# A change to a kernel

A Trainium2 kernel in raw Bass. Each change is traced through the code before it is run; then its result is given, and at the end why.

## The inputs

From the reference program:

~~~python
kernel_name = 'mk_flamingo_gated_d2_seqx_r4_040c79'
~~~

The reference program's inputs, by name, type and shape:

~~~text
x: float32 [2, 1024, 256]
ctx_768: float32 [2, 154, 192]
g_xattn: float32 [2]
g_ffn: float32 [2]
L0_xattn_Wq: float32 [256, 1024]
L0_xattn_Wk: float32 [192, 1024]
L0_xattn_Wv: float32 [192, 1024]
L0_xattn_Wo: float32 [1024, 256]
L0_xattn_bo: float32 [256]
L0_ffn_W1: float32 [8, 256, 1024]
L0_ffn_b1: float32 [8, 1024]
L0_ffn_W2: float32 [8, 512, 256]
L0_ffn_b2: float32 [8, 256]
L0_ffn_Wr: float32 [256, 8]
L0_ffn_br: float32 [8]
L1_xattn_Wq: float32 [256, 1024]
L1_xattn_Wk: float32 [192, 1024]
L1_xattn_Wv: float32 [192, 1024]
L1_xattn_Wout: float32 [1024, 256]
L1_xattn_bout: float32 [256]
L1_ffn_cn_w1: float32 [256, 256]
L1_ffn_cn_b1: float32 [256]
L1_ffn_cn_w2: float32 [256, 128]
L1_ffn_cn_b2: float32 [128]
L1_ffn_cn_w3: float32 [128, 64]
L1_ffn_cn_b3: float32 [64]
L1_ffn_cn_w4: float32 [64, 1]
L1_ffn_cn_b4: float32 [1]
L1_ffn_gc_w1: float32 [256, 128]
L1_ffn_gc_b1: float32 [128]
L1_ffn_gc_w2: float32 [128, 64]
L1_ffn_gc_b2: float32 [64]
L1_ffn_gc_w3: float32 [64, 1]
L1_ffn_gc_b3: float32 [1]
L1_ffn_adaptive_range: float32 [1]
~~~

## The kernel

This version passes the check below. Parts that the changes do not touch are left out, as marked.

~~~python
from contextlib import ExitStack
import numpy as np
import concourse.bass as bass
from concourse import mybir
F32 = mybir.dt.float32
F32R = mybir.dt.float32r
U32 = mybir.dt.uint32
ALU = mybir.AluOpType
ACT = mybir.ActivationFunctionType
AX = mybir.AxisListType
P = 128
EPS = 1e-5
# ... lines 13 to 25 left out
def flamingo(nc, t_in, out):
    B, S, D = t_in["x"].shape
    T = B * S
    NT = T // P
    DK = D // P
    _, NKEY, DC = t_in["ctx_768"].shape
    CK = DC // 2
    KEYS = B * NKEY
    INNER = t_in["L0_xattn_Wq"].shape[1]
    NC = INNER // P
    E, _, H2 = t_in["L0_ffn_W1"].shape
    H = H2 // 2
    HK = H // P
# ... lines 39 to 43 left out
    STEPS = 4 * NT
    GROUPS = STEPS // 2
    PAIR = 2 * P
# ... lines 47 to 53 stand in the diff
        sems = {}
        def sem(name):
            if name not in sems:
                sems[name] = ctx.enter_context(nc.semaphore(name))
            return sems[name]
        banks = ctx.enter_context(nc.psum_tensor("banks", [P, 8, 512], F32))
        x = sb("x", [P, NT, D])
        ident = sb("ident", [P, P])
# ... lines 62 to 77 left out
        before = sb("before", [P, P])
        def split_parts(offset, **shapes):
            with ExitStack() as place:
                if offset:
                    place.enter_context(nc.sbuf_tensor("before_" + "_".join(shapes), [P, offset], F32))
                return [place.enter_context(nc.sbuf_tensor(n, shape, F32R)) for n, shape in shapes.items()]
        W1_SIZE = E * DK * H2
        K_low, Wo_low = split_parts(W1_SIZE - NC * (KEYS + D), K_low=[P, NC, KEYS], Wo_low=[P, NC, D])
# ... lines 86 to 88 left out
        curT_high, = split_parts(NT * D, curT_high=[P, NB, DK, BLK])
        cw1_high, cw1_low = split_parts(W1_SIZE - NC * (KEYS + D) - 2 * DK * 256, cw1_high=[P, DK, 256],
                                        cw1_low=[P, DK, 256])
# ... lines 92 to 99 stand in the diff
            def part(self, n, pattern="p n -> p n", rows=P, dt=F32, **dims):
                view = self.buffer[0:rows, self.at:self.at + n]
                self.at += n
                if dt != F32:
                    view = view.bitcast(dt)
                return view.rearrange(pattern, **dims) if dims else view
        A_SIZE = 2 * NC * 308 + 2 * NC * 3 * P + 6 * 640 + 4 * NC * P
        K_high, Wo_high, V_high, V_low, q_high, q_low, pT_low = split_parts(
# ... lines 108 to 113 stand in the diff
        probs = reg_a.part(2 * 640, "p (r n) -> p r n", r=2)
        normed = reg_a.part(2 * 640, "p (r n) -> p r n", r=2)
        probsT = reg_a.part(2 * 640, "p (r n) -> p r n", r=2)
        q = reg_a.part(2 * NC * P, "p (r c n) -> p r c n", r=2, c=NC)
        oT = reg_a.part(2 * NC * P, "p (r c n) -> p r c n", r=2, c=NC)
        ctx_rem = oT.rearrange("p r c n -> p (r c n)")[0:CK, 0:4 * P].rearrange("p (k b n) -> p k b n", k=2, b=2)
        ctx_rows = probsT.rearrange("p r n -> p (r n)")[:, 0:3 * DC].rearrange("p (r d) -> p r d", r=3)
        reg_a.at = NC * KEYS + NC * D + 2 * NC * 3 * P + 2 * NC * PAIR + 10 * PAIR
        probs1 = reg_a.part(2 * 640, "p (r j n) -> p r j n", r=2, j=2)
        probs_row = probs1.rearrange("p r j n -> p r (j n)")
# ... lines 124 to 131 stand in the diff
        h2T = reg_a.part(NB * BLK, "p (j n) -> p j n", j=NB)
        h3T = reg_a.part(NB * BLK, "p (j n) -> p j n", j=NB)
        twist = reg_a.part(4 * D * NB, "p (t d) -> p t d", d=D)
        Wo0_high, Wo0_low = split_parts(0, Wo0_high=[P, NC, D], Wo0_low=[P, NC, D])
        oT_high, oT_low = split_parts(0, oT_high=[P, NC, PAIR], oT_low=[P, NC, PAIR])
        pT_high, = split_parts(4 * INNER, pT_high=[P, 2, 5, PAIR])
        curT_low, = split_parts(NC * 2 * 2 * P, curT_low=[P, NB, DK, BLK])
        oT0_low, = split_parts(6 * INNER, oT0_low=[P, 2, NC, P])
        reg_b = Region("region_b", 8704)
        Wk = reg_b.part(2 * INNER, "p (k n) -> p k n", rows=CK, k=2)
        Wv = reg_b.part(2 * INNER, "p (k n) -> p k n", rows=CK, k=2)
        Wq = reg_b.part(DK * INNER, "p (k n) -> p k n", k=DK)
        Wo = reg_b.part(NC * D, "p (c n) -> p c n", c=NC)
# ... lines 145 to 157 stand in the diff
        numbered = reg_b.part(TOP * NT * SLOTS // 2, "p (q j) -> p q j", dt=F16, q=TOP * NT)
        in_tile = reg_b.part(TOP * NT * SLOTS, "p (q j) -> p q j", q=TOP * NT)
        reg_b.at = 6 * INNER + NC * D
        iota_s = reg_b.part(SLOTS)
        slot_start = reg_b.part(SLOTS)
# ... lines 163 to 168 stand in the diff
            at[0] += n
            return view.rearrange(pattern, **dims) if dims else view
        cur = late(NT * D, "p (t d) -> p t d", t=NT)
# ... lines 172 to 215 left out
        tiles_base = sb("tiles_base", [P, E])
        iota_e = sb("iota_e", [P, E])
        iota_t = sb("iota_t", [P, NT])
# ... lines 219 to 225 stand in the diff
        xn_rows = nc.dram_tensor("xn_rows", [T, D], F32, kind="Internal").ap()
        y_slots = nc.dram_tensor("y_slots", [SLOTS * P, D], F32, kind="Internal").ap()
        row_of = slot_part[:, 0].rearrange("p c t -> p (c t)")
# ... lines 229 to 234 left out
        o_ps = banks[:, 6, :]
        misc_ps = banks[:, 7, :]
        block = ctx.enter_context(nc.Block())
        def finals(eng, *names_counts):
            for name, count in names_counts:
                eng.wait_ge(sem(name), count)
        def load_keys_values(eng, layer):
            for w, dst, name in (("Wk", Wk, "wk_in"), ("Wv", Wv, "wv_in")):
                src = t_in[f"L{layer}_xattn_{w}"].rearrange("(k p) n -> p k n", p=CK)
                eng.dma_start(dst, src).then_inc(sem(name), 16)
        def load_attention(eng, layer):
            n = f"L{layer}_xattn_"
            eng.dma_start(Wq[:], t_in[n + "Wq"].rearrange("(k p) n -> p k n", p=P)).then_inc(sem("wq_in"), 16)
            wo, bo = ("Wo", "bo") if layer == 0 else ("Wout", "bout")
            eng.dma_start(Wo if layer == 0 else Wo1, t_in[n + wo].rearrange("(k p) n -> p k n", p=P)).then_inc(sem("wo_in"), 16)
            eng.dma_start(gated_bo[:], t_in[n + bo].partition_broadcast(P)).then_inc(sem("bo_in"), 16)
# ... lines 251 to 279 left out
        def dve_kv(dve, L, kinds):
            for n, (kind, a, half) in enumerate(kv_units()):
# ... lines 282 to 285 left out
                if kind == "k":
                    for i in range(2):
                        rows = slice(64 * i, 64 * i + 64)
# ... lines 289 to 295 left out
                else:
                    for j in range(L.hs):
                        rows = slice(L.rw * j, L.rw * (j + 1))
# ... lines 299 to 340 left out
        def act_kv1(act, L, kinds, chunks=range(NC)):
            for n, (kind, a, half) in enumerate(KV1_UNITS):
# ... lines 343 to 350 left out
                else:
                    act.wait_ge(sem("v_zero"), 1)
                    for j in range(2):
                        rows = remainder_rows(j)
# ... lines 355 to 357 left out
        def dve_kv1(dve, L, kinds, chunks=range(NC)):
            for n, (kind, a, half) in enumerate(KV1_UNITS):
# ... lines 360 to 363 left out
                if kind == "k":
                    last = dve.scalar_tensor_tensor(K_low[:, a, :], bank[:, 0:KEYS], L.scale, K_high[:, a, :].bitcast(F32),
                                                    ALU.mult, ALU.subtract)
                elif kind == "v":
                    part = slice(half * 4, half * 4 + 4)
                    last = dve.tensor_tensor(V_low[:, part, a, :], bank.rearrange("p (c n) -> p c n", c=4),
                                             V_high[:, part, a, :].bitcast(F32), ALU.subtract)
                else:
                    dve.wait_ge(sem("v_zero"), 1)
                    for j in range(2):
                        rows, part = remainder_rows(j), slice(half * 4 + j, half * 4 + 4, 2)
                        last = dve.tensor_tensor(V_low[rows, part, 2, :],
# ... lines 376 to 392 left out
        def pe_split(pe, o, left, right, start, stop):
            pe.matmul(o, left[0], right[0], start=start, stop=False)
            pe.matmul(o, left[0], right[1], start=False, stop=False)
            return pe.matmul(o, left[1], right[0], start=False, stop=stop)
# ... lines 397 to 421 left out
            mm.then_inc(sem("o_ps"), 1)
# ... lines 423 to 427 left out
        def pe_attention(pe, L):
# ... lines 429 to 441 left out
            def emit(i, first, last, before, batch, after):
                for r in range(2):
                    t = 2 * i + r
                    t_first, t_last = first and r == 0, last and r == 1
# ... lines 446 to 508 left out
        def pe_pair_q(pe, g):
            for u in range(2):
                cols = slice((2 * g + u) * P, (2 * g + u + 1) * P)
# ... lines 512 to 515 left out
        def pe_pair_scores(pe, n):
            g, rows = n // 2, slice(n % 2 * P, (n % 2 + 1) * P)
# ... lines 518 to 534 left out
        def pe_pair_out(pe, r, bank, chunks, groups_done):
            rows = slice(r * P, (r + 1) * P)
# ... lines 537 to 659 left out
        def pool_rstd(pool, t, n, which, count, slot=None):
            at = slice(t, t + n) if isinstance(t, int) else bass.ds(t, n)
# ... lines 662 to 669 left out
        def tile_of(buf, t):
            if isinstance(t, int):
                return buf[:, t, :]
            return buf[:, bass.ds(t, 1), :].rearrange("p a d -> p (a d)")
# ... lines 674 to 678 left out
        def mix(dve, t, r, c):
            if c == 0:
                dve.wait_ge(sem(f"gathered{r}"), 32 * (t // 2 + 1) if isinstance(t, int) else (t - r) * 16 + 32)
# ... lines 682 to 684 left out
            dve.scalar_tensor_tensor(tile_of(x, t), y_pair[:, r, c, :], column_of(w, t), tile_of(x, t),
                                     ALU.mult, ALU.add).then_inc(sem("mixed" if c else "mixed_first"), 1)
        def dve_attention(dve, L):
# ... lines 688 to 720 left out
            def evacuate_o(s, g, r):
                dve.wait_ge(sem("o_high"), s + 1)
# ... lines 723 to 728 stand in the diff
                    t_first, t_last = first and r == 0, last and r == 1
                    for g in range(4):
# ... lines 731 to 749 left out
                            dve_normalize(dve, t + 2, xn)
                        if g == 2 and not first:
# ... lines 752 to 758 stand in the diff
            evacuate_o(STEPS - 1, 3, 1)
            add_y(dve, L, NT - 1, 1, misc_ps[:, 0:D])
            last_stats(dve, L)
        def add_y(dve, L, t, r, y):
# ... lines 763 to 765 left out
            dve.scalar_tensor_tensor(tile_of(x, t), y, gates[:, L.index:L.index + 1],
                                     x_biased[:, r, :], ALU.mult, ALU.add).then_inc(sem("y_done"), 1)
# ... lines 768 to 774 left out
        def dve_pairs(dve):
# ... lines 776 to 785 left out
            def pair_q_rest(count, g):
                part = slice(2 * g, 2 * g + 2)
                dve.wait_ge(sem("q2_high"), count)
                dve.tensor_tensor(q_low[:, part, :], misc_ps.rearrange("p (u n) -> p u n", u=2),
                                  q_high[:, part, :].bitcast(F32), ALU.subtract).then_inc(sem("q2_sb"), 1)
            def pair_x_rest(count):
                dve.wait_ge(sem("xt2_high"), count)
                dve.tensor_tensor(xT_low[:], misc_ps.rearrange("p (k n) -> p k n", k=DK),
                                  xT_high[:].bitcast(F32), ALU.subtract).then_inc(sem("xt2_sb"), 1)
# ... lines 795 to 801 left out
            def probsT_rest(n, s):
                dve.wait_ge(sem("pt2_high"), s + 1)
                at = slice(n % 2 * P, (n % 2 + 1) * P)
# ... lines 805 to 814 left out
            for at, keys in ((0, KEYS), (KEYS, 2 * P)):
                last = dve.scalar_tensor_tensor(ctx_shifted[:, :, at:at + keys],
# ... lines 817 to 899 left out
        def act_attention(act, L):
# ... lines 901 to 903 left out
            def evacuate_probsT(s, parity):
                act.wait_ge(sem("pt_ps"), s + 1)
                act.copy(probsT[:, parity, 512:640], probsT_ps[:, 512:640]).then_inc(sem("pt_sb_act"), 1)
            def evacuate_q(t, r, half):
                act.wait_ge(sem("q_ps"), 2 * t + half + 1)
                act.copy(q[:, r, 4 * half:4 * half + 4, :],
                         misc_ps.rearrange("p (c n) -> p c n", c=4)).then_inc(sem("q_sb"), 1)
            def evacuate_o(s, g, r):
                act.wait_ge(sem("o_ps"), s + 1)
                act.copy(oT0_high[:, r, 2 * g:2 * g + 2, :],
                         o_ps[:, 0:2 * P].rearrange("p (u n) -> p u n", u=2)).then_inc(sem("o_high"), 1)
            def exponentials(g, s):
                act.wait_ge(sem("bias_ready"), s + 1)
                pr = probs[:, g % 2, :].rearrange("p (j n) -> p j n", j=L.hs)
                for j in range(L.hs):
                    u, i = j // 2, j % 2
                    e = act.activation(pr[:, j, 0:L.keys], scores[:, g % 2, u, i * L.keys:(i + 1) * L.keys], ACT.Exp,
                                       bias=negmax[:, g % 2, j:j + 1], accum_out=sums[:, g % 2, j:j + 1])
# ... lines 922 to 930 left out
            act.copy(Wo0_high[:], Wo[:]).then_inc(sem("Wo_high"), 1)
            def emit(i, first, last, before, batch, after):
                for r in range(2):
                    t = 2 * i + r
                    t_first, t_last = first and r == 0, last and r == 1
                    for g in range(4):
                        s = 4 * t + g
                        if not (t_last and g == 3) and not (t_first and g == 0):
                            act.wait_ge(sem("p_norm"), s)
                            exponentials((g + 1) % 4, s + 1)
                        if not (t_first and g == 0):
                            evacuate_probsT(s - 1, (g - 1) % 2)
                        if not t_last:
                            if g == 0:
                                evacuate_xT(t + 1, 1 - r)
                            if g == 1:
# ... lines 947 to 952 stand in the diff
            evacuate_probsT(STEPS - 1, 1)
            for n in range(2):
                evacuate_o(STEPS - 2 + n, 2 + n, 1)
        def act_pairs(act):
            s0 = STEPS
            def x_high(count):
                act.wait_ge(sem("xt2_ps"), count)
                act.copy(xT_high[:], misc_ps.rearrange("p (k n) -> p k n", k=DK)).then_inc(sem("xt2_high"), 1)
# ... lines 961 to 964 left out
            def probsT_high(n, s):
                act.wait_ge(sem("pt_ps"), s0 + s + 1)
                at = slice(n % 2 * P, (n % 2 + 1) * P)
# ... lines 968 to 973 left out
            def exponentials(n, s):
                act.wait_ge(sem("bias_ready"), s0 + s + 1)
                for u in range(2):
                    e = act.activation(probs1[:, n % 2, u, 12 * u:12 * u + KEYS], scores[:, n % 2, u, 0:KEYS], ACT.Exp,
                                       bias=negmax[:, n % 2, u:u + 1], accum_out=sums[:, n % 2, u:u + 1])
# ... lines 979 to 982 left out
            act.copy(Wq_high[:], Wq[:]).then_inc(sem("Wq_high"), 1)
# ... lines 984 to 991 left out
            act.copy(Wo_high[:], Wo1).then_inc(sem("Wo_high"), 1)
            def emit(i, first, last):
                for n in range(8):
                    s = 8 * i + n
                    if not (first and n == 0):
                        probsT_high((n - 1) % 8, s - 1)
                    if not (last and n == 7):
                        exponentials((n + 1) % 8, s + 1)
                    if n < 2:
                        pair_q_high(4 * i + n + 3, n + 2)
                    if n == 5 and not last:
                        x_high(i + 2)
                    if n > 5 and not last:
                        pair_q_high(4 * i + n - 1, n - 6)
                    if n % 2 == 0 and not (first and n in (0, 2)):
                        o_high((n // 2 - 2) % 4, 4 * i + n // 2 - 2)
# ... lines 1008 to 1037 left out
            def emit(i, first, last, before, batch, after):
                for r in range(2):
                    t = 2 * i + r
                    for g in range(4):
                        s = 4 * t + g
                        pool.wait_ge(sem("recip_ready"), s + 1)
                        if not (first and r == 0 and g < 2):
                            pool.wait_ge(sem("pt_ps"), s - 1)
                        pr = probs[:, g % 2, :].rearrange("p (j n) -> p j n", j=L.hs)
                        whole = normed[:, g % 2, 0:512].rearrange("p (j n) -> p j n", j=L.hs)
                        rest = normed[:, g % 2, 512:640].rearrange("p (j n) -> p j n", j=L.hs)
                        rc = recip[:, g % 2, 0:L.hs].unsqueeze(2)
                        split = L.chunks * P
                        pool.tensor_tensor(whole, pr[:, :, 0:split], rc.broadcast_to([P, L.hs, split]), ALU.mult)
                        pool.tensor_tensor(rest, pr[:, :, split:L.width], rc.broadcast_to([P, L.hs, L.rw]),
                                           ALU.mult).then_inc(sem("p_norm"), 1)
                        if first and r == 0 and g // 2 == 0:
                            pool.wait_ge(sem("Wo_high"), 1)
                            pool.wait_ge(sem("kv_ps"), KV0)
                            part = slice(g % 2 * NC // 2, (g % 2 + 1) * NC // 2)
                            pool.tensor_tensor(Wo0_low[:, part], Wo[:, part], Wo0_high[:, part].bitcast(F32),
                                               ALU.subtract).then_inc(sem("Wo_split"), 1)
                        if g == 3 and not first:
                            pool_rstd(pool, t - 2, 1, "out", t - 1, slot=r)
                        if g == 2:
                            x_and_bias(pool, 0, t, r, None if first else t - 1)
# ... lines 1064 to 1071 left out
        def pool_pairs(pool):
            t0, s0 = NT, STEPS
            def emit(i, first, last):
                for n in range(8):
                    s, t, r, g = 8 * i + n, 2 * i + n // 4, n // 4, n % 4
                    gathering = not isinstance(t, int) or t + 5 < NT
                    pool.wait_ge(sem("recip_ready"), s0 + s + 1)
                    if g == 1 and gathering:
                        pool.wait_ge(sem("slot_now_ready"), t + 6)
                    rc = recip[:, n % 2, 0:2].unsqueeze(2).broadcast_to([P, 2, 320])
                    pool.tensor_tensor(probs1[:, n % 2], probs1[:, n % 2], rc, ALU.mult).then_inc(sem("p_norm"), 1)
                    if first and n in (1, 2):
                        pool.wait_ge(sem("Wo_high"), 2)
                        part = slice((n - 1) * NC // 2, n * NC // 2)
                        pool.tensor_tensor(Wo_low[:, part], Wo1[:, part], Wo_high[:, part].bitcast(F32),
                                           ALU.subtract).then_inc(sem("Wo1_split"), 1)
                    if g == 0 and (not isinstance(t, int) or 1 <= t <= NT - 4):
                        pool_rstd(pool, t + 3, 1, "in", t + 4, slot=3 - r)
                    if g == 0 and gathering:
                        slots_now(pool, t + 5, 1 - r, t + 4)
                    if g == 1 and gathering:
                        gather(pool, t + 5, 1 - r)
                    if n in (5, 7):
                        x_and_bias(pool, t0, 2 * i + n // 2 - 2, n // 2 - 2, None if first else t0 + 2 * i + n // 2 - 3)
                    if n == 1 and not (first or is_body(i, 1)):
                        pool_rstd(pool, 2 * i - 3, 1, "out", OUT + 2 * i - 2, slot=1)
                    if n == 7 and not first:
                        pool_rstd(pool, 2 * i - 2, 1, "out", OUT + 2 * i - 1, slot=0)
# ... lines 1100 to 1106 left out
            pool.wait_ge(sem("cw1_high"), 1)
            pool.tensor_tensor(cw1_low[:], cw1, cw1_high[:].bitcast(F32), ALU.subtract).then_inc(sem("cw1_split"), 1)
            pool_rstd(pool, NT - 2, 2, "out", 2 * OUT)
# ... lines 1110 to 1115 stand in the diff
                    if n >= 4:
                        pe.wait_ge(sem("xet_sb"), n - 3)
                    for k in range(DK):
                        mm = pe.transpose(banks[:, n % 4, k * P:(k + 1) * P], xn_all[:, n, k * P:(k + 1) * P], ident[:])
# ... lines 1120 to 1139 left out
        def pool_routing(pool):
            pool.wait_ge(sem("in_tile_ready"), 1)
            for c in range(TOP):
                n = slice(c * NT, (c + 1) * NT)
                pool.tensor_tensor(numbered[:, n], in_tile[:, n], token_id.unsqueeze(2).broadcast_to([P, NT, SLOTS]),
                                   ALU.mult).then_inc(sem("numbered_ready"), 1)
        def dve_routing(dve):
# ... lines 1147 to 1153 left out
            for t in range(NT):
                dve.tensor_scalar(xn_all[:, t, :], x[:, t, :], mean_var[:, t, 0:1], rstd[:, t:t + 1],
                                  ALU.subtract, ALU.mult).then_inc(sem("xe_ready"), 1)
            for t0 in range(0, NT, 4):
                at = slice(t0, t0 + 4)
# ... lines 1159 to 1168 left out
                for c in range(TOP):
                    last = dve.tensor_tensor(chosen[:, c, at], iota_e[:].unsqueeze(1).broadcast_to([P, 4, E]),
# ... lines 1171 to 1174 left out
            dve.tensor_tensor(weight[:, 0, :], top[:, :, 1], top[:, :, 0], ALU.subtract).then_inc(sem("margin_ready"), 1)
# ... lines 1176 to 1187 left out
            dve.tensor_scalar(owner[:], owner_f[:], float(E - 1), None, ALU.min).then_inc(sem("owner_ready"), 1)
# ... lines 1189 to 1205 left out
            for n in range(TOP * NT):
                rows = dve.tensor_scalar(in_row[:, n], iota_row16, row_of[:, n:n + 1], None, ALU.is_equal)
                if n % 8 == 7:
                    rows.then_inc(sem("in_row_ready"), 1)
            dve.wait_ge(sem("token_ps"), 1)
            dve.tensor_copy(token_of[:], banks[:, 6, 0:SLOTS]).then_inc(sem("token_ready"), 1)
            dve.wait_ge(sem("margin_exp"), 1)
            link(dve.tensor_scalar_add(weight[:, 2, :], weight[:, 1, :], 1.0))
            link(dve.reciprocal(weight[:, 0, :], weight[:, 2, :]))
# ... lines 1215 to 1220 stand in the diff
                    act.wait_ge(sem("logit_ps"), t - 3)
                act.copy(xeT[:, t % 4], banks[:, t % 4, 0:D].rearrange("p (k n) -> p k n", k=DK)).then_inc(sem("xet_sb"), 1)
# ... lines 1223 to 1354 stand in the diff
                pool.tensor_copy(token_now[:, r:r + 1], column_of(token_of, j)).then_inc(sem("token_now_ready"), 1)
            def gather_x(r):
                pool.indirect_dma_start(out=xg[:, r, :], out_offset=None, in_=xn_rows,
# ... lines 1358 to 1385 stand in the diff
            def ld(dst, src):
                eng.dma_start(dst, src).then_inc(sem("coupling_in"), 16)
            ld(cw1, t_in[n + "cn_w1"].rearrange("(k p) n -> p k n", p=P))
            ld(cw2, t_in[n + "cn_w2"].rearrange("(k p) n -> p k n", p=P))
            ld(cw3, t_in[n + "cn_w3"])
            ld(cw4, t_in[n + "cn_w4"])
# ... lines 1392 to 1418 left out
        def pe_stage(pe, kind, j, c):
# ... lines 1420 to 1429 left out
            elif kind == "l1":
                pe.wait_ge(sem("turn_sb"), NB * c + j + 1)
                for m in range(2):
                    for k in range(DK):
                        cols = slice(m * P, (m + 1) * P)
# ... lines 1435 to 1467 left out
            def emit(c):
                for kind, j in (FIRST_ORDER if is_first(c) else ORDER):
                    if is_first(c) and (kind, j) in AFTER:
                        global_layer(AFTER.index((kind, j)))
                    if is_first(c) and (kind, j) == ("l1", NB - 1):
                        pe.wait_ge(sem("g_sb"), 3)
                    pe_stage(pe, kind, j, c)
# ... lines 1475 to 1495 left out
        def act_coupling(act):
            act.wait_ge(sem("coupling_in"), 16 * LOADS)
            act.wait_ge(sem("halves_ready"), 1)
            def global_layer(n):
                dst, rows, bias = ((g1, P, gb1), (g2, 64, gb2), (g3, P, half_gb3))[n]
# ... lines 1501 to 1506 left out
            def emit(c):
                for kind, j in (FIRST_ORDER if is_first(c) else ORDER):
                    if is_first(c) and (kind, j) in AFTER:
                        global_layer(AFTER.index((kind, j)))
                    act_stage(act, kind, j, c)
# ... lines 1512 to 1572 left out
            def emit(c):
                if is_last(c):
                    turned_rest(dve, 2, c)
                    turned_rest(dve, 3, c)
                    for j in range(NB):
                        dve.wait_ge(sem("cur_ready"), NB * (c - 1) + j + 1)
                        gain(j, cur[:, 4 * j:4 * j + 4, :], "x_partial")
                    for j in range(NB):
                        coefficients(j, c)
                        last_twist(j)
                    return
                if not is_first(c):
                    turned_rest(dve, 2, c)
                    turned_rest(dve, 3, c)
                coefficients(0, c)
                coefficients(1, c)
                update(0, c)
                coefficients(2, c)
                coefficients(3, c)
                update(1, c)
                turned_rest(dve, 0, c + 1)
                update(2, c)
                turned_rest(dve, 1, c + 1)
                update(3, c)
# ... lines 1597 to 1605 left out
            def emit(c):
                for j in range(NB):
                    pool.wait_ge(sem("coef_ready"), NB * c + j + 1)
                    half = twist_half(pool, j, 0)
                    if not is_last(c):
                        half = twist_half(pool, j, 1)
                    half.then_inc(sem("twist_ready"), 1)
            cycles(pool, emit)
        @block.sync
        def _(sp):
            xs = t_in["x"].rearrange("b s d -> (b s) d").rearrange("(t p) d -> p t d", p=P)
            c2 = t_in["ctx_768"].rearrange("b s d -> (b s) d")
            sp.dma_start(ctx_rows[:, 0:2], c2[0:256].rearrange("(r p) d -> p r d", p=P)).then_inc(sem("ctx_in"), 16)
            sp.dma_start(ctx_rows[0:KEYS - 256, 2], c2[256:KEYS]).then_inc(sem("ctx_in"), 16)
            sp.dma_start(x[:, 0:4], xs[:, 0:4]).then_inc(sem("x_first"), 16)
            load_keys_values(sp, 0)
            for name, g in (("g_xattn", 0), ("g_ffn", 2)):
                sp.dma_start(gates[:, g:g + 2], t_in[name].partition_broadcast(P)).then_inc(sem("gates_in"), 16)
            load_attention(sp, 0)
# ... lines 1625 to 1641 stand in the diff
            outs = out.rearrange("b s d -> (b s) d").rearrange("(t p) d -> p t d", p=P)
            for j in range(NB):
                sp.wait_ge(sem("x_final"), j + 1)
                sp.dma_start(outs[:, 4 * j:4 * j + 4], x[:, 4 * j:4 * j + 4]).then_inc(sem("stored"), 16)
            sp.wait_ge(sem("stored"), 16 * NB)
        @block.gpsimd
        def _(pool):
            pool.memset(ident[:], 0.0).then_inc(sem("ident_zero"), 1)
# ... lines 1650 to 1671 left out
            pool_attention(pool, L0)
            pool_routing(pool)
            pool_experts(pool)
# ... lines 1675 to 1682 stand in the diff
                    pool.tensor_tensor(Wq_low[:, 0], Wq[:, 0], Wq_high[:, 0].bitcast(F32), ALU.subtract)\
                        .then_inc(sem("Wq_split"), 1)
# ... lines 1685 to 1702 left out
        def _(dve):
            dve.wait_ge(sem("ctxT_ps"), 1)
            dve.tensor_copy(ctxT[:, :, :], banks[0:CK, 0:2, 0:KEYS]).then_inc(sem("ctxT_ready"), 1)
# ... lines 1706 to 1757 left out
~~~

## The check

Each version is built for the chip and then run in the instruction-level simulator with its race detector on. The run must end, and the outputs must be finite and agree with the reference within bounds. A version can fail by a data race, a semaphore race, a deadlock, NaN or inf, wrong values, a read of memory that it has not written, or a refusal by the build. The simulator fills memory that was never written with NaN and refuses most reads of bytes that still belong to an earlier tile.

## Change 1, to the kernel above

~~~diff
--- before.py
+++ after.py
@@ -47,7 +47,8 @@
     PAIRS = NT // 2
     TOP = 2
     SLOTS = (TOP * T + E * (P - 1)) // P
-    assert SLOTS % 2 == 1
+    RING = 3
+    assert SLOTS % RING == 0
     with ExitStack() as ctx:
         def sb(name, shape, dt=F32):
             return ctx.enter_context(nc.sbuf_tensor(name, shape, dt))
@@ -92,8 +93,11 @@
         xT_high, xT_low = split_parts(W1_SIZE - NC * (KEYS + D) - 2 * DK * 256, xT_high=[P, DK, PAIR],
                                       xT_low=[P, DK, PAIR])
         Wq_high, Wq_low = split_parts(NT * D, Wq_high=[P, DK, INNER], Wq_low=[P, DK, INNER])
-        w1_region = sb("W1", [P, E * DK * H2])
-        W1 = w1_region[:].rearrange("p (e k n) -> p e k n", e=E, k=DK)
+        W2_SIZE = E * HK * D
+        W2_low, W2_high = split_parts(0, W2_low=[P, E, HK, D], W2_high=[P, E, HK, D])
+        W2_low_part, W2_high_part = split_parts(0, W2_low_part=[P, NT, W2_SIZE // NT], W2_high_part=[P, NT, W2_SIZE // NT])
+        w1_region = sb("W1", [P, W1_SIZE])
+        W2 = w1_region[:, 0:W2_SIZE].rearrange("p (t n) -> p t n", t=NT)
         class Region:
             def __init__(self, name, size):
                 self.buffer, self.at = sb(name, [P, size]), 0
@@ -108,6 +112,7 @@
             0, K_high=[P, NC, KEYS], Wo_high=[P, NC, D], V_high=[P, NC, 3, P], V_low=[P, NC, 3, P],
             q_high=[P, NC, PAIR], q_low=[P, NC, PAIR], pT_low=[P, 2, 5, PAIR])
         oT0_high, = split_parts(A_SIZE - 2 * NC * P, oT0_high=[P, 2, NC, P])
+        actT_high, actT_low = split_parts(RING * DK * H2, actT_high=[P, RING, HK, P], actT_low=[P, RING, HK, P])
         reg_a = Region("region_a", A_SIZE)
         K0 = reg_a.part(2 * NC * 308, "p (b c n) -> p b c n", b=2, c=NC)
         V = reg_a.part(2 * NC * 3 * P, "p (b c i n) -> p b c i n", b=2, c=NC, i=3)
@@ -124,8 +129,11 @@
         xn_odd = reg_a.part(D)
         assert reg_a.at <= A_SIZE
         reg_a.at = 0
-        b1 = reg_a.part(E * H2, "p (e n) -> p e n", e=E)
-        W2 = reg_a.part(E * HK * D, "p (e k n) -> p e k n", e=E, k=HK)
+        W1 = reg_a.part(RING * DK * H2, "p (r k n) -> p r k n", r=RING, k=DK)
+        reg_a.part(2 * RING * H)
+        a_act = reg_a.part(RING * H, "p (r m n) -> p r m n", r=RING, m=HK)
+        act_sum = reg_a.part(RING * H, "p (r m n) -> p r m n", r=RING, m=HK)
+        reg_a.at = 2 * W2_SIZE
         b2 = reg_a.part(E * D, "p (e n) -> p e n", e=E)
         reg_a.at = 0
         h1T = reg_a.part(NB * 2 * BLK, "p (j m n) -> p j m n", j=NB, m=2)
@@ -145,13 +153,11 @@
         Wo1 = reg_b.buffer[:, 8704 - NC * D:8704].rearrange("p (c n) -> p c n", c=NC)
         reg_b.at = 0
         xn_all = reg_b.part(NT * D, "p (t d) -> p t d", t=NT)
-        xg = reg_b.part(2 * D, "p (r d) -> p r d", r=2)
-        xgT = reg_b.part(2 * D, "p (r k n) -> p r k n", r=2, k=DK)
-        y_slot = reg_b.part(2 * D, "p (r d) -> p r d", r=2)
-        a_act = reg_b.part(2 * H, "p (r n) -> p r n", r=2)
-        g_act = reg_b.part(2 * H, "p (r n) -> p r n", r=2)
+        xg = reg_b.part(RING * D, "p (r d) -> p r d", r=RING)
+        xgT = reg_b.part(RING * D, "p (r k n) -> p r k n", r=RING, k=DK)
+        y_slot = reg_b.part(RING * D, "p (r d) -> p r d", r=RING)
+        reg_b.at = 6 * INNER + NC * D - 2 * H
         xeT = reg_b.buffer[:, reg_b.at - 4 * H:reg_b.at - 4 * H + 4 * D].rearrange("p (r k n) -> p r k n", r=4, k=DK)
-        actT = reg_b.part(2 * H, "p (r k n) -> p r k n", r=2, k=HK)
         F16 = mybir.dt.float16
         reg_b.at = NT * D
         in_row = reg_b.part(TOP * NT * P // 2, "p (q m) -> p q m", dt=F16, q=TOP * NT)
@@ -163,6 +169,9 @@
         iota_row = reg_b.part(P)
         token_id = reg_b.part(NT)
         iota_row16 = reg_b.part(P // 2, dt=F16)
+        b1_rows = reg_b.part(P, rows=E * 2 * HK)
+        b1 = reg_b.part(E * 2 * HK, "p (e m) -> p e m", e=E)
+        assert reg_b.at <= 8704
         at = [0]
         def late(n, pattern="p n -> p n", rows=P, **dims):
             view = w1_region[0:rows, at[0]:at[0] + n]
@@ -219,7 +228,7 @@
         slot_part = sb("slot_part", [P, 2, TOP, NT])
         slot_low = sb("slot_low", [P, TOP, NT], U32)
         token_of = sb("token_of", [P, SLOTS], U32)
-        token_now = sb("token_now", [P, 2], U32)
+        token_now = sb("token_now", [P, RING], U32)
         owner_cmp = xT.ap().rearrange("p r k n -> p (r k n)")[0:1, 0:SLOTS * E].rearrange("p (s e) -> p s e", s=SLOTS)
         owner_f = sb("owner_f", [1, SLOTS])
         owner = sb("owner", [1, SLOTS], mybir.dt.int32)
@@ -723,6 +732,10 @@
                 part = slice(2 * g, 2 * g + 2)
                 dve.tensor_tensor(oT0_low[:, r, part, :], o_ps[:, 0:2 * P].rearrange("p (u n) -> p u n", u=2),
                                   oT0_high[:, r, part, :].bitcast(F32), ALU.subtract).then_inc(sem("o_sb"), 1)
+            def W2_rest(t):
+                dve.wait_ge(sem("W2_high"), t + 1)
+                dve.tensor_tensor(tile_of(W2_low_part, t), tile_of(W2, t), tile_of(W2_high_part, t).bitcast(F32),
+                                  ALU.subtract).then_inc(sem("W2_split"), 1)
             def emit(i, first, last, before, batch, after):
                 for r in range(2):
                     t = 2 * i + r
@@ -752,7 +765,10 @@
                             aggregate(dve, t - 2, "out", None, slot=r)
                         if g == 3 and not t_first:
                             add_y(dve, L, t - 1, 1 - r, misc_ps[:, 0:D])
+                        if g == 0 and not t_first:
+                            W2_rest(t - 1)
             bodies(dve, L, emit)
+            W2_rest(NT - 1)
             evacuate_o(STEPS - 3, 1, 1)
             evacuate_probsT(STEPS - 1, 1)
             evacuate_o(STEPS - 2, 2, 1)
@@ -947,6 +963,10 @@
                                 evacuate_q(t + 1, 1 - r, 0)
                             if g == 2:
                                 evacuate_q(t + 1, 1 - r, 1)
+                        if g == 3:
+                            if t_first:
+                                act.wait_ge(sem("w2_in"), 16)
+                            act.copy(tile_of(W2_high_part, t), tile_of(W2, t)).then_inc(sem("W2_high"), 1)
                         if not (t_first and g < 2):
                             evacuate_o(s - 2, (g - 2) % 4, r if g >= 2 else 1 - r)
             bodies(act, L, emit)
@@ -1110,6 +1130,8 @@
         def pe_routing(pe):
             pe.wait_ge(sem("wr_in"), 32)
             pe.wait_ge(sem("y_done"), NT)
+            pe.wait_ge(sem("b1_in"), 16)
+            pe.transpose(misc_ps[:, 0:E * 2 * HK], b1_rows, ident[0:E * 2 * HK, 0:E * 2 * HK]).then_inc(sem("b1_ps"), 1)
             for n in range(NT + 3):
                 if n < NT:
                     pe.wait_ge(sem("xe_ready"), n + 1)
@@ -1215,6 +1237,8 @@
             link(dve.tensor_scalar_mul(weight[:, 2, :], weight[:, 0, :], gates[:, 2:3]))
             dve.tensor_tensor(weight[:, 3, :], weight[:, 1, :], weight[:, 2, :], ALU.mult).then_inc(sem("weight_ready"), 1)
         def act_routing(act):
+            act.wait_ge(sem("b1_ps"), 1)
+            act.copy(b1, misc_ps[:, 0:E * 2 * HK].rearrange("p (e m) -> p e m", e=E)).then_inc(sem("b1_ready"), 1)
             for t in range(NT):
                 act.wait_ge(sem("xet_ps"), t + 1)
                 if t >= 4:
@@ -1223,132 +1247,144 @@
             act.wait_ge(sem("margin_ready"), 1)
             act.activation(weight[:, 1, :], weight[:, 0, :], ACT.Exp).then_inc(sem("margin_exp"), 1)
             act.activation(table[:, 0:1], zero_eps[:, 0:1], ACT.Silu)
+        ROUNDS = SLOTS // RING
         def slot_bodies(eng, emit):
             emit(0)
-            with eng.Fori(1, SLOTS // 2 - 1) as i:
+            with eng.Fori(1, ROUNDS - 2) as i:
                 emit(i)
-            emit(SLOTS // 2 - 1)
-            emit(SLOTS // 2)
+            emit(ROUNDS - 2)
+            emit(ROUNDS - 1)
         def is_tile(j):
             return not isinstance(j, int) or j < SLOTS
         def body_tiles(i):
-            return [(2 * i + r, r) for r in range(2) if is_tile(2 * i + r)]
+            return [(RING * i + r, r) for r in range(RING)]
         def owner_of(eng, j):
             return eng.value_load(owner[0:1, j:j + 1] if isinstance(j, int) else owner[0:1, bass.ds(j, 1)],
                                   min_val=0, max_val=E - 1)
+        def after(r, n):
+            return (r + n) % RING, (r + n) // RING
         def sp_experts(sp):
             ys = y_slots.rearrange("(j p) d -> p j d", p=P)
-            sp.wait_ge(sem("xn_stored"), 16)
+            w1 = t_in["L0_ffn_W1"].rearrange("e (k p) n -> p e k n", p=P)
+            def load_w1(j, r):
+                e = owner_of(sp, j)
+                sp.dma_start(W1[:, r], w1[:, bass.ds(e, 1)].rearrange("p a k n -> p (a k) n")).then_inc(sem(f"w1_in{r}"), 16)
+            sp.wait_ge(sem("owner_ready"), 1)
+            for j in range(RING):
+                load_w1(j, j)
+            sp.wait_ge(sem("hg_ps"), 1)
+            load_w1(RING, 0)
             def emit(i):
-                first = isinstance(i, int) and i == 0
                 for j, r in body_tiles(i):
+                    if is_tile(j + 4):
+                        sp.wait_ge(sem("hg_ps"), j + 2)
+                        load_w1(j + 4, after(r, 1)[0])
                     sp.wait_ge(sem("ey_sb"), j + 1)
                     sp.dma_start(tile_of(ys, j), y_slot[:, r]).then_inc(sem(f"ey_out{r}"), 16)
-                    if first and r == 0:
+                    if isinstance(j, int) and j == 0:
+                        sp.wait_ge(sem("xn_stored"), 16)
                         load_keys_values(sp, 1)
             slot_bodies(sp, emit)
         def pe_experts(pe):
-            pe.wait_ge(sem("w1_in"), 16)
             pe.wait_ge(sem("owner_ready"), 1)
             pe.wait_ge(sem("token_ready"), 1)
-            def turn_x(j, i, r):
+            def turn_x(r, i):
                 pe.wait_ge(sem(f"xg_in{r}"), 16 * (i + 1))
                 for k in range(DK):
                     mm = pe.transpose(misc_ps[:, k * P:(k + 1) * P], xg[:, r, k * P:(k + 1) * P], ident[:])
                 mm.then_inc(sem("xgt_ps"), 1)
-            def hidden(e, r, part):
-                for k in range(DK):
-                    w = W1[:, bass.ds(e, 1), k, part * H:(part + 1) * H].rearrange("p a n -> p (a n)")
-                    mm = pe.matmul(banks[:, 2 * r + part, :], xgT[:, r, k, :], w, start=(k == 0), stop=(k == DK - 1))
-                mm.then_inc(sem("hg_ps" if part else "ha_ps"), 1)
-            turn_x(0, 0, 0)
-            e = owner_of(pe, 0)
+            def hidden(r, i):
+                pe.wait_ge(sem(f"w1_in{r}"), 16 * (i + 1))
+                for part in range(2):
+                    for m in range(HK):
+                        cols = slice(part * H + m * P, part * H + (m + 1) * P)
+                        for k in range(DK):
+                            mm = pe.matmul(banks[:, 2 * r + part, m * P:(m + 1) * P], W1[:, r, k, cols], xgT[:, r, k, :],
+                                           start=(k == 0), stop=(k == DK - 1))
+                    mm.then_inc(sem("hg_ps" if part else "ha_ps"), 1)
+            turn_x(0, 0)
             pe.wait_ge(sem("xgt_sb"), 1)
-            hidden(e, 0, 0)
-            turn_x(1, 0, 1)
-            hidden(e, 0, 1)
-            pe.wait_ge(sem("w2_in"), 16)
+            hidden(0, 0)
+            turn_x(1, 0)
+            pe.wait_ge(sem("W2_split"), NT)
             def emit(i):
-                first = isinstance(i, int) and i == 0
                 for j, r in body_tiles(i):
-                    final = not is_tile(j + 1)
-                    if not final:
-                        e_next = owner_of(pe, j + 1)
+                    if is_tile(j + 1):
                         pe.wait_ge(sem("xgt_sb"), j + 2)
-                        if not (first and r == 0):
-                            pe.wait_ge(sem("a_read"), j)
-                        hidden(e_next, 1 - r, 0)
-                    pe.wait_ge(sem("act_ready"), j + 1)
-                    if not first:
-                        pe.wait_ge(sem("at_sb"), j - 1)
-                    for k in range(HK):
-                        mm = pe.transpose(banks[:, 4 + r, k * P:(k + 1) * P], a_act[:, r, k * P:(k + 1) * P], ident[:])
-                    mm.then_inc(sem("at_ps"), 1)
-                    if not final:
-                        if not (first and r == 0):
-                            pe.wait_ge(sem("g_read"), j)
-                        hidden(e_next, 1 - r, 1)
+                        hidden(after(r, 1)[0], i + after(r, 1)[1])
                     if is_tile(j + 2):
-                        turn_x(j + 2, i + 1, r)
+                        turn_x(after(r, 2)[0], i + after(r, 2)[1])
                     e = owner_of(pe, j)
-                    pe.wait_ge(sem("at_sb"), j + 1)
-                    if not (first and r == 0):
+                    pe.wait_ge(sem("act_low"), j + 1)
+                    if not (isinstance(j, int) and j == 0):
                         pe.wait_ge(sem("ey_sb"), j)
                     for k in range(HK):
-                        w = W2[:, bass.ds(e, 1), k, :].rearrange("p a n -> p (a n)")
-                        mm = pe.matmul(o_ps[:, 0:D], actT[:, r, k, :], w, start=(k == 0), stop=(k == HK - 1))
+                        w = [part[:, bass.ds(e, 1), k, :].rearrange("p a n -> p (a n)") for part in (W2_high, W2_low)]
+                        mm = pe_split(pe, o_ps[:, 0:D], (actT_high[:, r, k, :], actT_low[:, r, k, :]), w, k == 0, k == HK - 1)
                     mm.then_inc(sem("ey_ps"), 1)
             slot_bodies(pe, emit)
         def act_experts(act):
+            act.wait_ge(sem("owner_ready"), 1)
             def evacuate_x(j, r):
                 act.wait_ge(sem("xgt_ps"), j + 1)
                 act.copy(xgT[:, r], misc_ps[:, 0:D].rearrange("p (k n) -> p k n", k=DK)).then_inc(sem("xgt_sb"), 1)
             def silu(j, r):
-                act.wait_ge(sem("a_read"), j + 1)
-                act.activation(a_act[:, r, :], a_act[:, r, :], ACT.Silu).then_inc(sem("silu_done"), 1)
+                e = owner_of(act, j)
+                act.wait_ge(sem("ha_ps"), j + 1)
+                for m in range(HK):
+                    last = act.activation(a_act[:, r, m, :], banks[:, 2 * r, m * P:(m + 1) * P], ACT.Silu,
+                                          bias=b1[:, bass.ds(e, 1), m:m + 1].rearrange("p a n -> p (a n)"))
+                last.then_inc(sem("silu_done"), 1)
+            def act_high(j, r, reused):
+                act.wait_ge(sem("act_ready"), j + 1)
+                if reused:
+                    act.wait_ge(sem("ey_ps"), j - 2)
+                act.copy(actT_high[:, r], act_sum[:, r]).then_inc(sem("act_high"), 1)
             evacuate_x(0, 0)
+            silu(0, 0)
             evacuate_x(1, 1)
-            silu(0, 0)
+            act_high(0, 0, False)
             def emit(i):
-                first = isinstance(i, int) and i == 0
                 for j, r in body_tiles(i):
-                    act.wait_ge(sem("at_ps"), j + 1)
-                    if not first:
-                        act.wait_ge(sem("ey_ps"), j - 1)
-                    act.copy(actT[:, r], banks[:, 4 + r, :].rearrange("p (k n) -> p k n", k=HK)).then_inc(sem("at_sb"), 1)
                     if is_tile(j + 1):
-                        silu(j + 1, 1 - r)
+                        silu(j + 1, after(r, 1)[0])
                     if is_tile(j + 2):
-                        evacuate_x(j + 2, r)
+                        evacuate_x(j + 2, after(r, 2)[0])
+                    if is_tile(j + 1):
+                        act_high(j + 1, after(r, 1)[0], not (isinstance(j, int) and j < 2))
             slot_bodies(act, emit)
             act.activation(table[:, 1:2], zero_eps[:, 0:1], ACT.Exp)
         def dve_experts(dve):
             dve.wait_ge(sem("owner_ready"), 1)
-            dve.wait_ge(sem("b12_in"), 32)
-            def inputs(j, r, wait_free):
+            dve.wait_ge(sem("b1_ready"), 1)
+            dve.wait_ge(sem("b2_in"), 16)
+            def gated(j, r):
                 e = owner_of(dve, j)
-                for part, buf, ps, read in ((0, a_act, "ha_ps", "a_read"), (1, g_act, "hg_ps", "g_read")):
-                    dve.wait_ge(sem(ps), j + 1)
-                    if wait_free:
-                        if part == 0:
-                            dve.wait_ge(sem("at_ps"), j - 1)
-                        else:
-                            dve.wait_ge(sem("act_ready"), j - 1)
-                    dve.tensor_tensor(buf[:, r, :], banks[:, 2 * r + part, :],
-                                      b1[:, bass.ds(e, 1), part * H:(part + 1) * H].rearrange("p a n -> p (a n)"),
-                                      ALU.add).then_inc(sem(read), 1)
-            inputs(0, 0, False)
+                dve.wait_ge(sem("silu_done"), j + 1)
+                dve.wait_ge(sem("hg_ps"), j + 1)
+                for m in range(HK):
+                    last = dve.scalar_tensor_tensor(act_sum[:, r, m, :], banks[:, 2 * r + 1, m * P:(m + 1) * P],
+                                                    b1[:, bass.ds(e, 1), HK + m:HK + m + 1].rearrange("p a n -> p (a n)"),
+                                                    a_act[:, r, m, :], ALU.add, ALU.mult)
+                last.then_inc(sem("act_ready"), 1)
+            def act_low(j, r):
+                dve.wait_ge(sem("act_high"), j + 1)
+                dve.tensor_tensor(actT_low[:, r], act_sum[:, r], actT_high[:, r].bitcast(F32), ALU.subtract)\
+                    .then_inc(sem("act_low"), 1)
+            gated(0, 0)
+            act_low(0, 0)
             def emit(i):
-                first = isinstance(i, int) and i == 0
                 for j, r in body_tiles(i):
                     if is_tile(j + 1):
-                        inputs(j + 1, 1 - r, not (first and r == 0))
+                        gated(j + 1, after(r, 1)[0])
                     e = owner_of(dve, j)
                     dve.wait_ge(sem("ey_ps"), j + 1)
-                    if not first:
+                    if not (isinstance(j, int) and j < RING):
                         dve.wait_ge(sem(f"ey_out{r}"), 16 * i)
                     dve.tensor_tensor(y_slot[:, r], o_ps[:, 0:D], b2[:, bass.ds(e, 1), :].rearrange("p a n -> p (a n)"),
                                       ALU.add).then_inc(sem("ey_sb"), 1)
+                    if is_tile(j + 1):
+                        act_low(j + 1, after(r, 1)[0])
             slot_bodies(dve, emit)
         def pool_experts(pool):
             def tokens_now(j, r):
@@ -1358,28 +1394,25 @@
                                         in_offset=bass.IndirectOffsetOnAxis(ap=token_now[:, r:r + 1], axis=0))\
                     .then_inc(sem(f"xg_in{r}"), 16)
             pool.wait_ge(sem("token_ready"), 1)
-            for j in range(2):
+            for j in range(RING):
                 tokens_now(j, j)
             pool.wait_ge(sem("xn_stored"), 16)
-            for j in range(2):
+            for j in range(RING):
                 pool.wait_ge(sem("token_now_ready"), j + 1)
                 gather_x(j)
             pool.wait_ge(sem("xg_in0"), 16)
-            tokens_now(2, 0)
+            tokens_now(RING, 0)
             def emit(i):
-                first = isinstance(i, int) and i == 0
                 for j, r in body_tiles(i):
-                    if is_tile(j + 2):
+                    if is_tile(j + 3):
+                        pool.wait_ge(sem("token_now_ready"), j + 4)
                         pool.wait_ge(sem("xgt_ps"), j + 1)
-                        pool.wait_ge(sem("token_now_ready"), j + 3)
-                    pool.wait_ge(sem("silu_done"), j + 1)
-                    pool.wait_ge(sem("g_read"), j + 1)
-                    pool.tensor_tensor(a_act[:, r, :], a_act[:, r, :], g_act[:, r, :], ALU.mult).then_inc(sem("act_ready"), 1)
-                    if is_tile(j + 2):
+                    if is_tile(j + 4):
+                        ahead, more = after(r, 1)
+                        pool.wait_ge(sem(f"xg_in{ahead}"), 16 * (i + more + 1))
+                        tokens_now(j + 4, ahead)
+                    if is_tile(j + 3):
                         gather_x(r)
-                    if is_tile(j + 3):
-                        pool.wait_ge(sem(f"xg_in{1 - r}"), 16 * (i + 1 + r))
-                        tokens_now(j + 3, 1 - r)
             slot_bodies(pool, emit)
         def load_coupling(eng):
             n = "L1_ffn_"
@@ -1625,17 +1658,16 @@
             sp.dma_start(x[:, 4:NT], xs[:, 4:NT]).then_inc(sem("x_rest"), 16)
             sp.dma_start(Wr[:], t_in["L0_ffn_Wr"].rearrange("(k p) e -> p k e", p=P)).then_inc(sem("wr_in"), 16)
             sp.dma_start(br[:], t_in["L0_ffn_br"].partition_broadcast(P)).then_inc(sem("wr_in"), 16)
-            sp.dma_start(W1, t_in["L0_ffn_W1"].rearrange("e (k p) n -> p e k n", p=P)).then_inc(sem("w1_in"), 16)
+            sp.dma_start(b1_rows, t_in["L0_ffn_b1"].rearrange("e (m n) -> (e m) n", n=P)).then_inc(sem("b1_in"), 16)
+            sp.dma_start(W2.rearrange("p t n -> p (t n)").rearrange("p (e k n) -> p e k n", e=E, k=HK),
+                         t_in["L0_ffn_W2"].rearrange("e (k p) n -> p e k n", p=P)).then_inc(sem("w2_in"), 16)
             sp.wait_ge(sem("xe_ready"), NT)
             sp.dma_start(xn_rows.rearrange("(t p) d -> p t d", p=P), xn_all).then_inc(sem("xn_stored"), 16)
-            sp.dma_start(b1[:], t_in["L0_ffn_b1"].rearrange("e n -> (e n)").partition_broadcast(P)
-                         .rearrange("p (e n) -> p e n", e=E)).then_inc(sem("b12_in"), 16)
             sp.dma_start(b2[:], t_in["L0_ffn_b2"].rearrange("e n -> (e n)").partition_broadcast(P)
-                         .rearrange("p (e n) -> p e n", e=E)).then_inc(sem("b12_in"), 16)
-            sp.dma_start(W2[:], t_in["L0_ffn_W2"].rearrange("e (k p) n -> p e k n", p=P)).then_inc(sem("w2_in"), 16)
+                         .rearrange("p (e n) -> p e n", e=E)).then_inc(sem("b2_in"), 16)
             sp_experts(sp)
-            for r in range(2):
-                sp.wait_ge(sem(f"ey_out{r}"), 16 * ((SLOTS + 1 - r) // 2))
+            for r in range(RING):
+                sp.wait_ge(sem(f"ey_out{r}"), 16 * (SLOTS // RING))
             load_attention(sp, 1)
             sp.wait_ge(sem("mixed"), 4)
             load_coupling(sp)
@@ -1675,8 +1707,8 @@
             pool.wait_ge(sem("ey_sb"), SLOTS)
             pool.memset(V_high[:, :, 2, :].bitcast(F32), 0.0)
             pool.memset(V_low[:, :, 2, :].bitcast(F32), 0.0).then_inc(sem("v_zero"), 1)
-            for r in range(2):
-                pool.wait_ge(sem(f"ey_out{r}"), 16 * ((SLOTS + 1 - r) // 2))
+            for r in range(RING):
+                pool.wait_ge(sem(f"ey_out{r}"), 16 * (SLOTS // RING))
             for t in range(5):
                 if t == 2:
                     pool.wait_ge(sem("Wq_high"), 1)
~~~

### Trace

**Step 1. Inventory, in diff order.**
- `RING = 3`, with an assert on `SLOTS`.
- `W2_low`/`W2_high`, plus `_part` aliases, laid over w1_region; `W2` is its first `W2_SIZE` words.
- `actT_high`/`actT_low` over region_a.
- region_a: W1 ring, `a_act`, `act_sum`, `b2`.
- region_b: three-deep `xg`, `xgT`, `y_slot`; xeT moved; `b1_rows` and `b1` added.
- `token_now` is 3 wide.
- `W2_rest` on DVE and the W2_high copy on ACT during attention.
- b1 transpose through bank 7, sems b1_in, b1_ps, b1_ready.
- The expert pipelines of SP, PE, ACT, DVE and Pool are rewritten with hidden values transposed, banks 0..5.
- Loads and final ey_out waits change.

**Step 2. Sizes.** The code implies D=256, H=512, HK=4, INNER=1024, NT=16, KEYS=308 and E=8. SLOTS = (4096+1016)//128 = 39, divisible by 3, and ROUNDS=13. W1_SIZE = 16384 words; W2_SIZE = 8192. W2_low is 0..8192 and W2_high is 8192..16384 of w1_region, an exact fit. That `split_parts` call stands before `w1_region = sb(...)`, so the base agrees.

**Step 3. region_a.** The W1 ring is 3*2*1024 = 6144 words. actT_high is 6144..7680 and actT_low 7680..9216. The skipped `reg_a.part(2 * RING * H)` is 3072 words, ending at 9216. a_act runs to 10752 and act_sum to 12288. b2 is 16384..18432, and A_SIZE = 4928+6144+3840+4096 = 19008. There is no overlap among them.

**Step 4. region_b.** xg is 4096..4864, xgT ..5632, y_slot ..6400. `reg_b.at` = 7168, so xeT is 5120..6144. It lies inside in_row (4096..6144). Can in_row overwrite xeT too early? in_row needs `row_of`, which needs every logit, so all xeT reads precede it. xg and y_slot overlay in_row and numbered; their last readers are the matmuls behind token_ps, and gather_x follows token_ready. After 8192: 39+39+128+16+64 gives 8478, b1_rows to 8606, b1 to 8670, under 8704. Attention's Wo and oT0_low end at 8192, so the early b1_rows load is clear. Wo1 (6656..8704) covers b1, but `load_attention(sp, 1)` follows all ey_out waits.

**Step 5. W2 split.** ACT copies tile t at `g == 3`, sixteen times, after w2_in ≥ 16. DVE does W2_rest(t-1) at g==0 for t=1..15 with W2_high ≥ t, then W2_rest(15). W2_split reaches 16=NT. W2_low overlays W2: does the subtract destroy unread input? Each tile is 512 words, in and out at identical addresses, after ACT's copy of that tile. The in-place form reads each element before writing it.
Deadlock? ACT's copy in step 4t-1 needs p_norm 4t-1, bias_ready 4t+1 and pt_ps 4t-1, all fed by work before DVE's end of step 4t. For the last one, ACT needs pt_ps 63 for step 62; PE issues that transpose before the matmuls of o(61), the first output whose evacuation W2_rest(15) holds back. PE's exact lines are left out; the printed dependencies form no cycle.

**Step 6. b1.** Input [64,128], identity [64,64], output [128,64] in bank 7: legal. y_done NT frees the bank. Row (e m) becomes column, so b1[p,e,m] is b1[e, m*128+p]; the halves `m` and `HK + m` match a and g. ACT's copy precedes its xeT copies, so PE work after xet_sb follows the read of bank 7. ACT itself reads b1 as bias without waiting for b1_ready. Is that a same-engine hazard? ACT is strict FIFO, and silu(0) waits ha_ps, which follows xet_sb increments made by later ACT copies. The chain orders it, in the way the last increment of a printed loop covers earlier instructions.

**Step 7. W1 ring.** Loads 0,1,2 follow owner_ready, which follows attention's use of region_a. Load 3 waits hg_ps ≥ 1. At j=0, `hg_ps` ≥ 2 then load 4 into slot 1, just read by hidden(1). At j=34, load 38; j=35 gives 39, none. Each slot has one DMA in flight, as the previous one was consumed before hg_ps rose. The Fori covers i=1..10, with max j=32 and j+4=36, so dynamic trips never overrun. `(a k)` merges since a is one long.

**Step 8. PE and banks.** hidden(j+1) writes banks last used by j-2. Before it PE ran ey(j-1), waiting act_low ≥ j, which follows gated(j-1) and thus both reads of j-2. ha_ps rises when bank 2r is finished and PE moves to 2r+1; ACT and PE do not share a bank. Each start flag clears bits over the bank, but earlier m groups are complete. o_ps waits ey_sb ≥ j; bank 7 is reused after xgt_sb ≥ j+2. W1 slice [d,h] against xgT [d,token] gives [h,token], the layout ey needs as its stationary operand.

**Step 9. ACT and DVE.** evacuate_x(j+2) overwrites xgT of j-1, after silu(j+1) saw ha_ps ≥ j+2. a_act of j-2 is free by the step 8 chain. gated(j+1) overwrites act_sum of j-2 after silu_done ≥ j+2, which follows ACT's act_high(j-2). act_high(3) waits ey_ps ≥ 1, the reader of slot 0. act_low(j+1) follows DVE's wait ey_ps ≥ j+1. The formula `(g + b) * silu(a + b)` is retained. DVE has one PSUM tensor, one SBUF tensor and a [P,1] scalar: legal.

**Step 10. Cycle search.** Trip j: PE hidden(j+1), turn_x(j+2), ey(j) needing act_low(j), made in trip j-1. ACT silu(j+1), evacuate_x(j+2), act_high(j+1) needing gated(j+1), which needs only silu and hg_ps. DVE's ey add needs ey_ps and the store of j-3, `16 * i`. SP's trip j-3 needs hg_ps j-1 and ey_sb j-2. Every edge points backwards. At the start evacuate_x(1) waits turn_x(1), before PE's W2_split wait.

**Step 11. Pool.** At j=0: token_now_ready ≥ 4, four having been made; xgt_ps ≥ 1; xg_in1 ≥ 16; tokens_now(4,1); gather 3 into slot 0. At j=2: ahead=0, more=1, xg_in0 ≥ 32, the gather of 3. j=35 gathers 38. Counts agree.

**Step 12. Hand-over to layer 1.** Final ey_out is 16*13 per slot. V memsets wait ey_sb 39, after every region_a reader. PE's later kv work is after ey(38), which saw act_low 39, so banks 0..5 are free. ACT's K_high waits on that work. `W2_high` under K_low is safe, as DVE waited ey_ps 39. DVE now holds more `value_load` values (about 24 against 14); the Trainium skill does not say how many registers there are.

**Step 13. Weighing.** No ordering, count or layout fault follows. The riskiest new access is W2_low written over W2, closed by `dve.wait_ge(sem("W2_high"), t + 1)`. Residual doubt lies in builder matters: registers, a dynamic bias on ACT, and float32r tiles written under alias names. The forecast is a pass.

Verdict before the run: it passes the check (chance of passing: 77 in 100).

### Result

The version read memory that it had not written, or went out of bounds.

~~~text
RuntimeError: Attempt to read data for sbuf tensor W2_high (id: 40) accessed memory that's potentially conflicting with
  - W2_high_part (line 84, 
~~~

## Trying a fix

The message says that a read through the SBUF tensor `W2_high` touches bytes held by another tensor, `W2_high_part`, allocated at line 84, which is the allocation in `split_parts`; the rest of the message is cut. Change 1 allocates `W2_high` as [P, E, HK, D] and `W2_high_part` as [P, NT, W2_SIZE // NT] at the same addresses. During attention ACT writes only `W2_high_part`. After `W2_split`, PE reads the weights as `W2_high`, a tensor that nothing has written, so the simulator treats the bytes as another tensor's. Step 13 only named alias names as a residual doubt. `W2_low_part` and `W2_low` have the same slip in the DVE write and the PE read. The repair has to supply one tensor per half, with the tile form as a view of it. Doing so at the allocation leaves every writer and reader unchanged.

~~~diff
--- before.py
+++ after.py
@@ -96,5 +96,6 @@
         W2_SIZE = E * HK * D
         W2_low, W2_high = split_parts(0, W2_low=[P, E, HK, D], W2_high=[P, E, HK, D])
-        W2_low_part, W2_high_part = split_parts(0, W2_low_part=[P, NT, W2_SIZE // NT], W2_high_part=[P, NT, W2_SIZE // NT])
+        W2_low_part, W2_high_part = [part[:].rearrange("p e k n -> p (e k n)").rearrange("p (t n) -> p t n", t=NT)
+                                     for part in (W2_low, W2_high)]
         w1_region = sb("W1", [P, W1_SIZE])
         W2 = w1_region[:, 0:W2_SIZE].rearrange("p (t n) -> p t n", t=NT)
~~~

Both halves are now written and read under one tensor each. The two rearranges keep the flat order, 16 tiles of 512 words over 8192, so addresses, counts and space totals stay the same, and `tile_of` already takes such a view in `W2`. The new risk is small: a view in place of a tensor handle. More weight lies on faults that the early stop may have hid, in the later expert rounds or the hand-over to layer 1, though their counts agree on a recount. Chance of passing: 77 in 100.

The patched version passed the check.

The run confirms that one tensor per half, tiled as a view, satisfies the check, and that no second fault was hidden behind the stop; the patched version was not run on a chip. The addresses, instructions and waits are those of the failing version, so the patch only quiets the check. It adds no order and gives up nothing of the change. The `W2_low` half is mended by the same line, and no run tested it alone.

## Why change 1 failed

The rule comes from the check's wording, that most reads of bytes still belonging to an earlier tile are refused, and from the message: bytes count as those of the SBUF tensor through which they were written. `split_parts` calls `nc.sbuf_tensor` for every name. Before the change, `W2` and `W1` were each written and read through one buffer.

By the code, a chip would read the intended bytes, since the offsets are equal and `W2_split` orders the writes before the reads (chip: not run).

The trace in hindsight. Step 1 called the `_part` tensors aliases. Step 2 placed `W2_low` and `W2_high`, closed on the fit and the base address, and did not examine the second `split_parts` call. Step 5 followed the writes but named the subtract's output `W2_low`, where the code writes `W2_low_part`. Step 8 followed PE's work, but neither step asked who writes `W2_high` before PE reads it. Searching for its writers finds none.

Step 13 did list "float32r tiles written under alias names" as a doubt, but filed it under builder matters and forecast a pass. It called the `W2_low` write over `W2` the riskiest access. The patched version keeps that write and passes. The sizes recounted in steps 2 to 4 hold.

To carry over. When a change allocates a second tensor over the same bytes to get another shape, check for each read that the same tensor handle, or a view of it, made the last write. Equal addresses and a correct semaphore do not satisfy this simulator.
